# A change to a kernel

A Trainium2 kernel in raw Bass. Each change is traced through the code before it is run; then its result is given, and at the end why.

## The inputs

From the reference program:

~~~python
kernel_name = 'mk_xattn_ffn_d2_seqx_r8_5e05f7'
~~~

The reference program's inputs, by name, type and shape:

~~~text
x: float32 [128, 64, 128]
ctx_1024: float32 [128, 64, 128]
mask_BxS2_bf0: bool [128, 64]
L0_xattn_Wq: float32 [128, 128]
L0_xattn_bq: float32 [128]
L0_xattn_Wk: float32 [128, 128]
L0_xattn_bk: float32 [128]
L0_xattn_Wv: float32 [128, 128]
L0_xattn_bv: float32 [128]
L0_xattn_Wo: float32 [128, 128]
L0_xattn_bo: float32 [128]
L0_ffn_norm_scale: float32 [128]
L0_ffn_gate_w: float32 [32, 128]
L0_ffn_gate_b: float32 [32]
L0_ffn_w1: float32 [32, 256, 128]
L0_ffn_b1: float32 [32, 256]
L0_ffn_w2: float32 [32, 128, 128]
L0_ffn_b2: float32 [32, 128]
L1_xattn_Wq: float32 [128, 128]
L1_xattn_bq: float32 [128]
L1_xattn_Wk: float32 [128, 128]
L1_xattn_bk: float32 [128]
L1_xattn_Wv: float32 [128, 128]
L1_xattn_bv: float32 [128]
L1_xattn_Wo: float32 [128, 128]
L1_xattn_bo: float32 [128]
L1_ffn_gate_w: float32 [8, 128]
L1_ffn_w1: float32 [8, 352, 128]
L1_ffn_w3: float32 [8, 352, 128]
L1_ffn_w2: float32 [8, 128, 352]
~~~

## The kernel

This version passes the check below. Parts that the changes do not touch are left out, as marked.

~~~python
from contextlib import ExitStack
from functools import partial
import concourse.bass as bass
from concourse import mybir
F32 = mybir.dt.float32
BF16 = mybir.dt.bfloat16
F16 = mybir.dt.float16
I32 = mybir.dt.int32
U32 = mybir.dt.uint32
U8 = mybir.dt.uint8
ALU = mybir.AluOpType
ACT = mybir.ActivationFunctionType
AX = mybir.AxisListType
P = 128
B, S, D = 128, 64, 128
HEADS = 16
HD = D // HEADS
TOKENS = B * S
TILES = TOKENS // P
ITERS = TILES // 2
UNITS = 4
SCALE = float(HD) ** -0.5
EPS = 1e-5
MASKED = -1e30
E0, K0, F0 = 32, 4, 128
E1, K1, F1 = 8, 2, 352
F1_BLOCKS = [128, 128, 96]
GROUP = 4
FIXED = {"ident": P, "cos": S, "sin": S, "gate_w": E0 + E1, "max_to": 4 * S, "den_of": 64, "bias_t": 9, "head_of": 4,
# ... lines 30 to 40 stand in the diff
ARENA = 15904
ROW = D + 2 * K0
class Step:
    def __init__(self, m, c, base=0):
        self.m, self.c, self.base = m, c, base
        self.n = m * 2 + c
        self.half = m + c // 2
        self.par = c % 2
        self.g = self.n + base
    def at(self, k):
        return Step(self.m, self.c + k, self.base)
    def first(self, k):
        return isinstance(self.g, int) and self.g < k
class Quad(Step):
    def __init__(self, m4, c, base=0):
        super().__init__(m4 * 2, c, base)
        self.m4 = m4
        self.quad = c % 4
        self.fourth = m4 + c // 4
    def at(self, k):
        return Quad(self.m4, self.c + k, self.base)
# ... lines 62 to 68 stand in the diff
        def sem(name):
            return ctx.enter_context(nc.semaphore(name))
        bank = [ctx.enter_context(nc.psum_tensor(f"bank{i}", [P, 512], F32)) for i in range(8)]
        X = sb("X", [P, TILES, D])
        token_of_slot = sb("token_of_slot", [P, SLOT_TILES[0]], I32)
        W = sb("W", [P, E0 * 3 * F0])
        top = sb("top", [P, TILES, 8])
        top_at = sb("top_at", [P, TILES, 8], U32)
        wts = sb("wts", [P, TILES, K1])
# ... lines 78 to 83 stand in the diff
            at = sum(list(FIXED.values())[:list(FIXED).index(name)])
            return fixed[:, at:at + FIXED[name]]
        ident, cos, sin, gate_w, max_to, den_of, bias_t, head_of, gate_b = (
            part_of(n) for n in ("ident", "cos", "sin", "gate_w", "max_to", "den_of", "bias_t", "head_of", "gate_b"))
        bias_r = part_of("bias_r").rearrange("p (l d) -> p l d", l=2)
        before = sb("before", [P, P], BF16)
# ... lines 90 to 93 left out
        mask_rows = sb("mask_rows", [P, TILES, S], BF16)
# ... lines 95 to 103 left out
        def carve(width, dt=F32):
            lo = place[0]
            place[0] += width if dt in (F32, I32, U32) else (width + 1) // 2
            assert place[0] <= ARENA, place[0]
            v = arena[:, lo:place[0]]
            return v if dt == F32 else v.bitcast(dt)
# ... lines 110 to 118 left out
        expert_in = sem("expert_in")
        const_in, mask_in, wm_in = sem("const_in"), sem("mask_in"), sem("wm_in")
        b_in, b_moved = sem("b_in"), sem("b_moved")
        setup_dve, setup_pool = sem("setup_dve"), sem("setup_pool")
        mask_zero = sem("mask_zero")
        bv_wo = sem("bv_wo")
        bo_split = sem("bo_split")
        def setup():
# ... lines 127 to 132 left out
            parts = [carve(3 * F0, BF16)[0:E0] for _ in range(3)]
# ... lines 134 to 146 left out
            def store_bias_parts(sp):
                for n, moved in enumerate((1, 3, 4)):
                    sp.wait_ge(b_moved, moved)
                    sp.dma_start(bias_parts[n], parts[n]).then_inc(b_in, 16)
# ... lines 151 to 161 left out
            def convert(dve):
# ... lines 163 to 168 left out
                nc.vector.tensor_scalar(mask_rows[:].rearrange("b i s -> b (i s)"), mask_u8, MASKED, None,
                                        ALU.mult).then_inc(setup_dve, 1)
                dve.wait_ge(bv_wo, 1)
                nc.vector.tensor_tensor(bo_f.rearrange("p (l d) -> p l d", l=2),
                                        bank[0][:, 0:2 * D].rearrange("p (l d) -> p l d", l=2), bias_r,
                                        ALU.add).then_inc(bo_split, 1)
# ... lines 175 to 186 left out
                for c in (1, 2):
                    dve.wait_ge(bo_split, 5 + 2 * c)
                    for q in range(2):
                        nc.vector.scalar_tensor_tensor(bo3[q][:], bo_p[c][:, q * D:(q + 1) * D], ident[:, c:c + 1],
                                                       bo3[q][:], ALU.mult, ALU.add).then_inc(bo_split, 1)
                dve.wait_ge(b_in, 32)
                nc.vector.tensor_copy(parts[0], part_f).then_inc(b_moved, 1)
                dve.wait_ge(b_moved, 1)
                nc.vector.tensor_tensor(rest, part_f, parts[0], ALU.subtract).then_inc(b_moved, 1)
                dve.wait_ge(b_moved, 2)
                nc.vector.tensor_copy(parts[1], rest).then_inc(b_moved, 1)
                dve.wait_ge(b_moved, 3)
                nc.vector.tensor_tensor(parts[2], rest, parts[1], ALU.subtract).then_inc(b_moved, 1)
# ... lines 200 to 219 left out
        x_in = [sem(f"x_in{q}") for q in range(2)]
        ctx_in = [sem(f"ctx_in{q}") for q in range(2)]
        t_stored = [sem(f"t_stored{q}") for q in range(2)]
        gathered = [sem(f"gathered{q}") for q in range(2)]
        weights_out = sem("weights_out")
# ... lines 225 to 229 left out
        s = {n: sem(n) for n in names}
        def attention(layer):
# ... lines 232 to 250 left out
            gb = carve2(2 * K0 * D) if layer else None
# ... lines 252 to 272 left out
            with nc.Block() as block:
                @block.sync
                def _(sp):
                    def load(i):
# ... lines 277 to 279 left out
                        if not layer:
                            sp.dma_start(tiles(X, i), x_rows[:, bass.ds(i.n * 2, 2), :]).then_inc(x_in[q], 16)
                        sp.dma_start(ctx_t[q].rearrange("p (i d) -> p i d", i=2),
                                     ctx_rows[:, bass.ds(i.n * 2, 2), :]).then_inc(ctx_in[q], 16)
# ... lines 284 to 304 left out
                    for q in range(2):
                        sp.wait_ge(t_stored[q], 16 * (ITERS + base) // 2)
# ... lines 307 to 311 left out
                def _(pool):
                    def gather(i, k):
                        if k == 0 and i.n >= 2:
                            hold(pool, s["combined"], i.n - 1)
                        for j in range(2):
                            at, to = i.n * 2 + j, (j * K0 + k) * D
                            nc.gpsimd.indirect_dma_start(
                                out=gb[i.par][:, to:to + D], out_offset=None, in_=ys,
                                in_offset=bass.IndirectOffsetOnAxis(ap=slot[:, at, k:k + 1], axis=0),
                            ).then_inc(gathered[i.par], 16)
                    def scale_inputs(i):
                        ve, rs = small["ve_a"][i.par], small["rs_a"][i.par]
                        if not layer:
                            hold(pool, s["moments_a"], i.g + 1)
                            nc.gpsimd.tensor_scalar(ve, small["mv_a"][i.par].rearrange("p (i c) -> p i c", i=2)[:, :, 1],
                                                    EPS, None, ALU.add).then_inc(s["eps_a"], 1)
# ... lines 328 to 335 left out
                    def spread(i, dst, src, done):
                        nc.gpsimd.tensor_tensor(
# ... lines 338 to 340 left out
                            ALU.mult).then_inc(s[done], 1)
                    def scale_outputs(i):
# ... lines 343 to 347 left out
                        if not layer:
                            hold(pool, s["moments_r"], i.g + 1)
                            nc.gpsimd.tensor_scalar(ve[:, 2:4], var, 1.0 + EPS, EPS * EPS, ALU.mult, ALU.add)
                            nc.gpsimd.tensor_scalar(ve[:, 0:2], var, EPS, None, ALU.add).then_inc(s["pool_r"], 1)
                            nc.gpsimd.tensor_scalar(nm, mean, -1.0, None, ALU.mult).then_inc(s["mean_r"], 1)
# ... lines 353 to 356 left out
                        pool.wait_ge(s["mean_r"], i.n + 1 + 2 * ITERS if layer else i.n * 2 + 2)
# ... lines 358 to 414 left out
                def _(dve):
                    def stats(i, st, mv, stats_sem, moments_sem):
# ... lines 417 to 421 left out
                        hold(dve, s[stats_sem], i.g * 2 + 2)
# ... lines 423 to 425 left out
                        if layer:
                            hold(dve, s[moments_sem], i.g + 1)
                            moments = mv[q].rearrange("p (i c) -> p i c", i=2)
                            at_output = mv is small["mv_r"]
                            nc.vector.tensor_scalar(small["nm" if at_output else "nm_a"][q], moments[:, :, 0], -1.0, None,
                                                    ALU.mult).then_inc(s["neg_r" if at_output else "neg_a"], 1)
# ... lines 432 to 434 left out
                    def combine(i):
# ... lines 436 to 441 left out
                        nc.vector.tensor_tensor(tiles(X, i), tiles(X, i), rows_sum.rearrange("p (i d) -> p i d", i=2),
                                                ALU.add).then_inc(s["combined"], 1)
# ... lines 444 to 460 left out
                    def read_logits(i):
# ... lines 462 to 467 left out
                        else:
                            nc.vector.tensor_tensor(dst, src, gate_b[:].unsqueeze(1).broadcast_to([P, 2, E0]),
                                                    ALU.add).then_inc(s["logits"], 1)
# ... lines 471 to 483 left out
                    def divide(i):
# ... lines 485 to 488 left out
                        nc.vector.tensor_tensor(aoT[q], O_[:, 0:2 * D], rec, ALU.mult).then_inc(s["o_normed"], 1)
# ... lines 490 to 497 left out
                    def rotate(i):
# ... lines 499 to 501 left out
                        nc.vector.tensor_tensor(QKs[i.par], QKe, QKr, ALU.add).then_inc(s["rope"], 1)
                    def add_output(i):
                        hold(dve, s["wo_psum"], i.g + 1)
                        nc.vector.tensor_tensor(tiles(X, i), R_[:, 0:2 * D].rearrange("p (i d) -> p i d", i=2),
                                                tiles(X, i), ALU.add).then_inc(s["added"], 1)
# ... lines 507 to 559 left out
                def _(act):
# ... lines 561 to 582 left out
                    def place_values(i):
                        act.wait_ge(s["v_psum"], i.g + 1)
                        for u in range(2):
                            rows = slice(64 * u, 64 * u + 64)
# ... lines 587 to 592 left out
                    def expert_rows(i):
                        q = i.par
                        act.wait_ge(s["rstd_r"], i.g + 1)
                        if not i.first(2):
                            act.wait_ge(t_stored[q], 16 * (i.half + base // 2))
# ... lines 598 to 657 left out
                def _(pe):
                    tiles_rb = [(r, b) for b in range(2) for r in range(UNITS)]
                    def scores(i):
# ... lines 661 to 670 left out
                        if not layer:
                            for r, b in tiles_rb:
                                rows = slice(32 * r, 32 * r + 32)
# ... lines 674 to 679 left out
                        for w in range(2):
                            for r, b in tiles_rb:
                                rows = slice(32 * r, 32 * r + 32)
# ... lines 683 to 694 left out
                    def turned(i):
                        hold(pe, s["qbd"], i.g + 1)
                        if not layer:
                            for r, u in tiles_rb:
                                rows = slice(32 * r, 32 * r + 32)
                                nc.tensor.matmul(U_[r][64 * u:64 * u + 64, :], Mk[i.par][rows, 0:S], sel_of[rows, :],
                                                 start=True, stop=False, skip_group_check=True)
                        for sq in range(4):
                            for r, u in tiles_rb:
                                rows = slice(32 * r, 32 * r + 32)
# ... lines 705 to 712 left out
                        for j in range(2):
                            for r, u in tiles_rb:
                                rows = slice(32 * r, 32 * r + 32)
# ... lines 716 to 744 left out
                    def inputs(i):
                        q = i.par
                        pe.wait_ge(ctx_in[q], (i.half + i.base // 2 + 1) * 16)
# ... lines 748 to 859 left out
        chain = sem("chain")
        chained = [0]
        hot = sem("hot")
        ranks = sem("ranks")
        expo = sem("expo")
        at_least = sem("at_least")
        owner = sem("owner")
        slot_iota = sem("slot_iota")
        counted = sem("counted")
        def inverse_iotas(K, NT):
            return carve(NT * K, F16), carve(TILES // 4)
        def slots(layer):
            E, K = (2 * E1, K1) if layer else (E0, K0)
            NT = SLOT_TILES[layer]
            TE = TILES * E
            chunks = TE // 512
            place[0] = 0
            iota_s, ids = inverse_iotas(K, NT)
            oh = carve(TE * K, BF16)
            CT, POS = carve(TE), carve(TE)
            running = carve(TE + 1)
            INC, since = running[:, 1:TE + 1], running[:, 0:TE]
            TMP = CT
            iota_f, iota_e = carve(E), carve(E, BF16)
            at_b = carve(TILES * K * 4, BF16)
            top_slots = carve(TILES * 8)
            expw = carve(TILES * K)
            wsum = carve(TILES)
            wrec = carve(TILES)
            count = carve(E)
            count_i = carve(E, I32)
            padded = carve(E)
            pad_end = carve(E)
            shift = carve(E)
            diag = carve(E)
            my_end = carve(1)
            slot_f = carve(TILES * K)
# ... lines 897 to 900 left out
            ie = lambda v: v.rearrange("p (i e) -> p i e", e=E)
            ei = lambda v: v.rearrange("p (e i) -> p e i", e=E)
# ... lines 903 to 905 left out
            done_chunks = TILES * E0 // 512 if layer else 0
            w = 512 // E
            with nc.Block() as block:
                @block.gpsimd
                def _(pool):
                    nc.gpsimd.iota(iota_f, pattern=[[1, E]], base=0, channel_multiplier=0,
                                   allow_small_or_imprecise_dtypes=True).then_inc(slot_iota, 1)
                    nc.gpsimd.iota(start_of_tile, pattern=[[P, NT]], base=0, channel_multiplier=0,
                                   allow_small_or_imprecise_dtypes=True).then_inc(slot_iota, 1)
                    pool.wait_ge(hot, done_chunks + chunks)
                    nc.gpsimd.iota(iota_s, pattern=[[1, NT], [0, K]], base=0, channel_multiplier=0,
                                   allow_small_or_imprecise_dtypes=True).then_inc(slot_iota, 1)
                    nc.gpsimd.iota(ids, pattern=[[P, TILES // 4]], base=1, channel_multiplier=1,
                                   allow_small_or_imprecise_dtypes=True).then_inc(slot_iota, 1)
                @block.vector
                def _(dve):
                    def link(ins):
                        chained[0] += 1
                        ins.then_inc(chain, 1)
                        dve.wait_ge(chain, chained[0])
                    for k in range(K):
                        last = nc.vector.tensor_copy(
# ... lines 928 to 932 left out
                    link(nc.vector.tensor_tensor(ik(expw), top[:, :, 0:K],
                                                 top[:, :, 0:1].broadcast_to([P, TILES, K]), ALU.subtract))
                    dve.wait_ge(slot_iota, 4 * layer + 2)
                    link(nc.vector.tensor_copy(iota_e, iota_f))
# ... lines 937 to 950 left out
                    link(nc.vector.tensor_reduce(wsum, ik(expw), AX.X, ALU.add))
                    link(nc.vector.reciprocal(wrec, wsum))
                    link(nc.vector.tensor_tensor(w_k, ik(expw),
                                                 wrec.unsqueeze(2).broadcast_to([P, TILES, K]), ALU.mult))
                    weighed_at[0] = chained[0]
                    dve.wait_ge(counted, done_chunks + chunks)
                    link(nc.vector.tensor_tensor_scan(INC, ones_f[:].broadcast_to([P, TE]), CT, 0.0,
                                                      ALU.mult, ALU.add))
                    ends = ei(INC)[:, :, TILES - 1]
                    nc.vector.tensor_copy(count[:, 0:1], ends[:, 0:1])
                    link(nc.vector.tensor_tensor(count[:, 1:E], ends[:, 1:E], ends[:, 0:E - 1], ALU.subtract))
                    link(nc.vector.tensor_scalar(count_i, count, float(P - 1), None, ALU.add))
                    link(nc.vector.tensor_scalar(count_i, count_i, -P, None, ALU.bitwise_and))
# ... lines 964 to 969 stand in the diff
                    link(nc.vector.tensor_tensor(diag[0:E, :], pad_end[0:E, :], ident[0:E, 0:E], ALU.mult))
                    link(nc.vector.tensor_reduce(my_end[0:E, :], diag[0:E, :], AX.X, ALU.add))
                    nc.vector.tensor_scalar(ge[0:E, :], start_of_tile[0:E, :], my_end[0:E, :], None,
                                            ALU.is_ge).then_inc(at_least, 1)
                    link(nc.vector.tensor_tensor(ei(since), ei(since), shift.unsqueeze(2).broadcast_to([P, E, TILES]),
                                                 ALU.add))
                    for c in range(chunks):
                        last = nc.vector.tensor_tensor(ie(POS)[:, c * w:(c + 1) * w, :],
                                                       bank[c][:, :].rearrange("p (i e) -> p i e", e=E),
                                                       since.rearrange("p (e i) -> p i e", e=E)[:, c * w:(c + 1) * w, :],
                                                       ALU.add)
                    link(last)
                    if layer:
                        for k in range(K):
                            link(nc.vector.tensor_tensor(
# ... lines 985 to 996 left out
                    rows = 1 if layer else P
# ... lines 998 to 1010 left out
                def _(act):
                    act.wait_ge(chain, chained_before + 1)
# ... lines 1013 to 1023 left out
                def _(pe):
# ... lines 1025 to 1034 left out
                    rows = 1 if layer else P
                    nc.tensor.matmul(bank[7][0:rows, 0:NT], ones_b[0:E, 0:rows], ge[0:E, :], start=True, stop=True
                                     ).then_inc(owner, 1)
                if not layer:
                    @block.sync
                    def _(sp):
                        sp.wait_ge(chain, weighed_at[0])
                        sp.dma_start(ts_rows[:, :, D:ROW], pay[:]).then_inc(weights_out, 16)
        hots_high, hots_low = sem("hots_high"), sem("hots_low")
        scaled = sem("scaled")
        summed = sem("summed")
        split = sem("split")
        def invert(layer):
            K = K1 if layer else K0
            NT = SLOT_TILES[layer]
            PAIRS = TILES // 2
            QUARTER = TILES // 4
            base = layer * PAIRS
            place[0] = 0
            iota_s, ids = inverse_iotas(K, NT)
            high_i, low_i = carve(TILES * K, I32), carve(TILES * K, I32)
# ... lines 1056 to 1061 stand in the diff
                if not layer:
                    assert place[0] <= ARENA - b12_words
                    @block.sync
                    def _(sp):
                        sp.wait_ge(b_moved, 5)
                        sp.dma_start(b12[0:3], bias_parts).then_inc(b_in, 16)
# ... lines 1068 to 1070 left out
                @block.vector
                def _(dve):
                    nc.vector.tensor_scalar(ik(high_i), slot[:, :, 0:K], 7, None, ALU.arith_shift_right)
                    nc.vector.tensor_scalar(ik(low_i), slot[:, :, 0:K], P - 1, None, ALU.bitwise_and
                                            ).then_inc(split, 1)
                    dve.wait_ge(split, 2 * layer + 1)
# ... lines 1077 to 1082 stand in the diff
                            dve.wait_ge(summed, n + base - 2)
                        for part, w, hot, done in ((low, P, hot_low, hots_low), (high, NT, hot_high, hots_high)):
                            nc.vector.tensor_tensor(
                                hot[c].rearrange("p (i s k) -> p i s k", i=2, k=K),
                                iota_s[:, 0:w * K].rearrange("p (s k) -> p s k", k=K).unsqueeze(1)
# ... lines 1088 to 1097 stand in the diff
                            link(nc.vector.tensor_scalar(found, total[0][:, 0:NT], -1.0, None, ALU.add))
                        else:
                            link(nc.vector.tensor_scalar(offset, total[g][:, 0:NT], 1.0, float(g * QUARTER * P),
                                                         ALU.min, ALU.mult))
                            link(nc.vector.tensor_tensor(found, found, offset, ALU.add))
                            link(nc.vector.tensor_tensor(found, found, total[g][:, 0:NT], ALU.add))
                    nc.vector.tensor_scalar(token_of_slot[:, 0:NT], found, 0.0, None, ALU.max)
                @block.scalar
                def _(act):
# ... lines 1107 to 1109 left out
                    for n in range(PAIRS):
                        c = n % 3
                        act.wait_ge(hots_low, n + base + 1)
                        if n >= 3:
                            act.wait_ge(summed, n + base - 2)
                        for j in range(2):
                            at = (2 * n + j) % QUARTER
                            last = nc.scalar.activation(
                                by_id[c].rearrange("p (i k s) -> p i k s", i=2, k=K)[:, j, :, :],
                                hot_low[c].rearrange("p (i s k) -> p i k s", i=2, k=K)[:, j, :, :], ACT.Copy,
                                scale=ids[:, at:at + 1])
                        last.then_inc(scaled, 1)
                @block.tensor
                def _(pe):
                    for n in range(PAIRS):
                        c = n % 3
                        g, in_g = n // (QUARTER // 2), n % (QUARTER // 2)
                        pe.wait_ge(hots_high, n + base + 1)
# ... lines 1128 to 1139 stand in the diff
        e = {n: sem(n) for n in ("xt_psum", "xt", "h_psum", "clipped", "gated", "hidden", "ht_psum", "ht", "y_psum",
                                 "y", "own", "own_w", "weighed")}
        e1 = {n: sem(n) for n in ("h1_psum", "silu1", "hidden1", "ht1_psum", "ht1", "y1_psum")}
# ... lines 1143 to 1164 stand in the diff
            for k in range(K1):
                for j in range(2):
                    xt = X[:, 2 * n + j, :]
                    at = (j * K1 + k) * D
                    src = xt if k == 0 else res[r][:, j * D:(j + 1) * D]
                    last = nc.vector.scalar_tensor_tensor(
                        res[r][:, j * D:(j + 1) * D], gb[q][:, at:at + D],
                        wts[:, 2 * n + j, k:k + 1], src, ALU.mult, ALU.add)
                last.then_inc(final_sum, 1)
                if k < K1 - 1:
                    dve.wait_ge(final_sum, n * K1 + k + 1)
        def final_store(sp, n, res):
            sp.wait_ge(final_sum, (n + 1) * K1)
            sp.dma_start(out_rows[:, 2 * n:2 * n + 2, :],
                         res[n % 2].rearrange("p (i d) -> p i d", i=2)).then_inc(stored[n % 2], 16)
        def group_loop(eng, lo, hi, body):
            with eng.Fori(lo // 2, hi // 2) as m:
                for c in range(2):
                    body(m, c)
# ... lines 1184 to 1187 left out
        def gather(pool, n, XE, arrived):
            R = len(XE)
            for c in range(GROUP):
                nc.gpsimd.indirect_dma_start(
                    out=XE[n % R][:, c * ROW:(c + 1) * ROW], out_offset=None, in_=ts,
                    in_offset=bass.IndirectOffsetOnAxis(ap=token_of_slot[:, n * GROUP + c:n * GROUP + c + 1], axis=0),
                ).then_inc(arrived[n % R], 16)
        def store_results(sp, i, YE):
            sp.wait_ge(e["y"], i.g + 1)
            sp.dma_start(ys_rows[bass.ds(i.n, 1)].rearrange("a p c d -> p (a c) d"),
                         YE[i.par].rearrange("p (c d) -> p c d", c=GROUP)
                         ).then_inc(results_out[i.par], 16)
# ... lines 1200 to 1222 left out
        def transposed_rows(i, pe, XE, A_):
# ... lines 1224 to 1228 left out
            last.then_inc(e["xt_psum"], 1)
# ... lines 1230 to 1235 left out
        def experts0():
            groups = SLOT_TILES[0] // GROUP
            place[0] = 0
            XE = [carve(GROUP * ROW) for _ in range(4)]
            XT, GL, LN, HA, AT, YE = (carve2(GROUP * D) for _ in range(6))
# ... lines 1241 to 1245 left out
            with nc.Block() as block:
# ... lines 1247 to 1254 left out
                def _(sp):
                    group_loop(sp, 0, groups, lambda m, c: store_results(sp, Step(m, c), YE))
                    for q in range(2):
                        sp.wait_ge(results_out[q], 16 * groups // 2)
                @block.tensor
                def _(pe):
                    held = [ctx.enter_context(pe.register(f"experts{q}")) for q in range(2)]
                    def hidden(i, half, own):
                        if half == 0:
                            pe.wait_ge(e["xt"], i.g + 1)
                        if not i.first(2):
                            pe.wait_ge(e["clipped"], (i.g - 2) * 2 + half + 1)
# ... lines 1267 to 1311 left out
                def _(act):
                    def body(i, ahead, main, behind):
                        nx, pv = i.at(1), i.at(-1)
                        if ahead:
                            act.wait_ge(e["xt_psum"], nx.g + 1)
# ... lines 1317 to 1325 left out
                def _(dve):
                    def row_weights(i):
                        dve.wait_ge(slots_in[i.quad], (i.fourth + 1) * 16 * GROUP)
                        dve.nop(nofuse=True)
                        rows = XE[i.quad].rearrange("p (c f) -> p c f", c=GROUP)
# ... lines 1331 to 1338 left out
                        nc.vector.tensor_reduce(row_w[i.quad], ck(own_w), AX.X, ALU.add).then_inc(e["weighed"], 1)
                    def body(i, ahead, main, behind):
# ... lines 1341 to 1343 left out
                        if main:
                            for half in range(2):
                                dve.wait_ge(e["h_psum"], i.g * 2 + half + 1)
# ... lines 1347 to 1357 left out
                        if behind:
                            dve.wait_ge(e["y_psum"], pv.g + 1)
                            if not pv.first(2):
                                dve.wait_ge(results_out[pv.par], pv.half * 16)
                            dve.nop(nofuse=True)
                            nc.vector.tensor_tensor(YE[pv.par].rearrange("p (c d) -> p c d", c=GROUP),
                                                    Y_[:, :].rearrange("p (c d) -> p c d", c=GROUP),
                                                    row_w[pv.quad].unsqueeze(2).broadcast_to([P, GROUP, D]), ALU.mult
                                                    ).then_inc(e["y"], 1)
                    pipeline_in_quads(dve, groups, 0, body)
        def experts1():
            groups = SLOT_TILES[1] // GROUP
            base = SLOT_TILES[0] // GROUP
            place[0] = 0
            XE = [carve(GROUP * ROW) for _ in range(WIDE_RING)]
            XT, YE = (carve2(GROUP * D) for _ in range(2))
            SI, HM = carve2(F1), carve2(F1)
            AT = carve2(3 * P)
            gb = [carve(2 * K1 * D) for _ in range(SUM_RING)]
# ... lines 1377 to 1411 stand in the diff
                def every_tile(eng, body):
                    at = lambda k: Step(0, k, base)
                    body(at(-1), 2, False, False, False, True)
                    for n in range(groups):
                        for c in range(GROUP):
                            body(at(n), c, n > 0 or c > 0, n > 0 or c > 1, True, c == 2 and n < groups - 1)
                    body(at(groups), 0, True, True, False, False)
                    body(at(groups), 1, False, True, False, False)
                def tiles_of(eng, body):
                    at = lambda k: Step(0, k, base)
                    body(at(-1), 2, False, False, False, True)
                    for n in (0, 1):
                        for c in range(GROUP):
                            body(at(n), c, n > 0 or c > 0, n > 0 or c > 1, True, c == 2)
# ... lines 1426 to 1433 stand in the diff
                    body(at(groups), 1, False, True, False, False)
                def back(i, c, k):
                    return (i.at(-1), c - k + GROUP) if c < k else (i, c - k)
                @block.tensor
                def _(pe):
                    held = [ctx.enter_context(pe.register(f"experts_1_{q}")) for q in range(2)]
                    own = {}
                    def body(i, c, lag1, lag2, main, ahead):
                        if c == 0:
                            own[0] = digits(word_of(held[i.par]), E1) if main else None
                            own[1] = digits(word_of(held[i.at(-1).par]), E1) if lag1 else None
                        if main and c == 0:
                            hold(pe, e["xt"], i.g + 1)
                        if main:
                            r = c % 2
                            if not (isinstance(i.n, int) and i.n * GROUP + c < 2):
# ... lines 1450 to 1479 left out
                        if ahead:
                            nx = i.at(1)
                            pe.reg_load(held[nx.par], group_experts[0:1, bass.ds(nx.n, 1)])
                            pe.wait_ge(wide_in[nx.n % WIDE_RING], (nx.n // WIDE_RING + 1) * 16 * GROUP)
# ... lines 1484 to 1487 left out
                            last.then_inc(e["xt_psum"], 1)
                    every_tile(pe, body)
                @block.scalar
                def _(act):
                    def body(i, c, lag1, lag2, main, ahead):
# ... lines 1493 to 1503 left out
                        if ahead:
                            nx = i.at(1)
                            act.wait_ge(e["xt_psum"], nx.g + 1)
# ... lines 1507 to 1509 left out
                def _(dve):
                    def body(i, c, lag1, lag2, main, ahead):
                        if main:
                            dve.wait_ge(e1["silu1"], i.n * GROUP + c + 1)
                            nc.vector.tensor_tensor(HM[c % 2], H_[2 * (c % 2) + 1][:, 0:F1], SI[c % 2], ALU.mult
                                                    ).then_inc(e1["hidden1"], 1)
                        if lag2:
                            j, d = back(i, c, 2)
# ... lines 1518 to 1530 stand in the diff
        slots(0)
        invert(0)
        experts0()
        attention(1)
        chained_before = chained[0]
# ... lines 1536 to 1538 left out
def kernel(**inputs):
# ... lines 1540 to 1546 left out
    half = np.arange(D).reshape(HEADS, 2, HD // 2)[:, ::-1].reshape(-1)
# ... lines 1548 to 1565 left out
    arrays["casts"] = np.ascontiguousarray(np.concatenate(
        [np.triu(np.ones((P, P), np.float32), 1), seq_rows,
         (np.arange(P)[:, None] % 32 - 4 == np.arange(512)[None, :] // P).astype(np.float32)], axis=1))
    fixed = {"ident": np.eye(P), "cos": np.cos(angle), "sin": np.sin(angle) * sign,
             "gate_w": np.concatenate([i["L0_ffn_gate_w"].T, i["L1_ffn_gate_w"].T], axis=1),
# ... lines 1571 to 1573 left out
             "bias_t": np.stack([i["L0_xattn_bq"], i["L0_xattn_bk"], i["L1_xattn_bq"], i["L1_xattn_bk"],
                                 i["L1_xattn_bq"][half], i["L1_xattn_bk"][half], i["L0_xattn_bv"], i["L1_xattn_bv"],
                                 i["L0_ffn_norm_scale"]], axis=1),
             "head_of": np.arange(P)[:, None] // HD % 4 == np.arange(4)[None, :],
             "gate_b": np.broadcast_to(i["L0_ffn_gate_b"], (P, E0)),
             "bias_r": np.broadcast_to(np.concatenate([i["L0_xattn_bo"], i["L1_xattn_bo"]]), (P, 2 * D))}
    arrays["fixed"] = np.ascontiguousarray(np.concatenate([fixed[n].astype(np.float32) for n in FIXED], axis=1))
    args = {n: nc.dram_tensor("in_" + n, v.shape, mybir.dt.from_np(v.dtype), kind="ExternalInput").ap()
            for n, v in arrays.items()}
# ... lines 1583 to 1589 stand in the diff
~~~

## The check

Each version is built for the chip and then run in the instruction-level simulator with its race detector on. The run must end, and the outputs must be finite and agree with the reference within bounds. A version can fail by a data race, a semaphore race, a deadlock, NaN or inf, wrong values, a read of memory that it has not written, or a refusal by the build. The simulator fills memory that was never written with NaN and refuses most reads of bytes that still belong to an earlier tile.

## Change 1, to the kernel above

~~~diff
--- before.py
+++ after.py
@@ -30,11 +30,14 @@
          "gate_b": E0, "bias_r": 2 * D}
 FLAG = 65536
 SLOT_TILES = [TOKENS * K0 // P + E0, TOKENS * K1 // P + 2 * E1]
-EARLY = 44
-EARLY_GROUPS = (EARLY * K1 + E1) // GROUP
-ADDS_FROM = EARLY_GROUPS + 1
+EARLY = 52
+EARLY_TILES = EARLY * K1 + E1
+EARLY_GROUPS = EARLY_TILES // GROUP
+FIRST_ADD = EARLY_TILES + 6
 WIDE_RING = 12
-SUM_RING = 4
+SUM_RING = 6
+LOADS_AHEAD = 5
+assert TILES - EARLY <= 2 * SUM_RING
 RING = 4
 STORE_LAG = 6
 LIMIT = 7.0
@@ -62,7 +65,7 @@
 def hold(eng, sem, value):
     eng.wait_ge(sem, value)
     eng.nop(nofuse=True)
-def build(nc, a, out, ts, ys, bias_parts):
+def build(nc, a, out, ts, ys, yt, bias_parts):
     with ExitStack() as ctx:
         def sb(name, shape, dt=F32):
             return ctx.enter_context(nc.sbuf_tensor(name, shape, dt))
@@ -78,6 +81,7 @@
         pay = sb("pay", [P, TILES, 2 * K0])
         tile_e = sb("tile_e", [P, SLOT_TILES[0]])
         slot = sb("slot", [P, TILES, K0], I32)
+        row_of_slot = slot[:].rearrange("p i k -> p (i k)")[:, 0:SLOT_TILES[1]]
         group_experts = sb("group_experts", [1, SLOT_TILES[0] // GROUP], I32)
         fixed = sb("fixed", [P, sum(FIXED.values())])
         def part_of(name):
@@ -964,6 +968,11 @@
                     link(nc.vector.tensor_copy(padded, count_i))
                     link(nc.vector.tensor_tensor_scan(pad_end, ones_f[:].broadcast_to([P, E]), padded, 0.0,
                                                       ALU.mult, ALU.add))
+                    if layer:
+                        late_by = my_end
+                        link(nc.vector.tensor_scalar(late_by, pad_end[:, E1 - 1:E1], -1.0, float(EARLY_TILES * P),
+                                                     ALU.mult, ALU.add))
+                        link(nc.vector.tensor_scalar(pad_end[:, E1:E], pad_end[:, E1:E], late_by, None, ALU.add))
                     link(nc.vector.tensor_tensor(shift, pad_end, padded, ALU.subtract))
                     link(nc.vector.tensor_tensor(shift, shift, ends, ALU.subtract))
                     link(nc.vector.tensor_tensor(shift, shift, count, ALU.add))
@@ -1056,6 +1065,8 @@
             high, low = carve(TILES * K, F16), carve(TILES * K, F16)
             hot_low, by_id, hot_high = ([carve(2 * K * w, F16) for _ in range(3)] for w in (P, P, NT))
             offset, found = carve(NT), carve(NT)
+            in_quarter, second = carve(NT), carve(NT)
+            unused = carve(2)
             total = bank[0:4]
             ik = lambda v: v.rearrange("p (i k) -> p i k", k=K)
             with nc.Block() as block:
@@ -1077,6 +1088,25 @@
                     nc.vector.tensor_copy(high, high_i)
                     nc.vector.tensor_copy(low, low_i).then_inc(split, 1)
                     dve.wait_ge(split, 2 * layer + 2)
+                    def link(ins):
+                        chained[0] += 1
+                        ins.then_inc(chain, 1)
+                        dve.wait_ge(chain, chained[0])
+                    def add_quarter(g):
+                        dve.wait_ge(summed, base + (g + 1) * QUARTER // 2)
+                        of = [bank[4 * k + g][:, 0:NT] for k in range(K1)]
+                        if g == 0:
+                            nc.vector.tensor_scalar(second, of[1], 1.0, None, ALU.min)
+                            link(nc.vector.tensor_copy(found, of[0]))
+                            link(nc.vector.tensor_tensor(found, found, of[1], ALU.add))
+                        else:
+                            nc.vector.scalar_tensor_tensor(second, of[1], 1.0, second, ALU.min, ALU.add)
+                            link(nc.vector.tensor_copy(in_quarter, of[0]))
+                            link(nc.vector.tensor_tensor(in_quarter, in_quarter, of[1], ALU.add))
+                            link(nc.vector.tensor_scalar(offset, in_quarter, 1.0, float(g * QUARTER * P),
+                                                         ALU.min, ALU.mult))
+                            link(nc.vector.tensor_tensor(in_quarter, in_quarter, offset, ALU.add))
+                            link(nc.vector.tensor_tensor(found, found, in_quarter, ALU.add))
                     for n in range(PAIRS):
                         c = n % 3
                         if n >= 3:
@@ -1088,10 +1118,24 @@
                                 .broadcast_to([P, 2, w, K]),
                                 ik(part)[:, 2 * n:2 * n + 2, :].unsqueeze(2).broadcast_to([P, 2, w, K]),
                                 ALU.is_equal).then_inc(done, 1)
-                    def link(ins):
-                        chained[0] += 1
-                        ins.then_inc(chain, 1)
-                        dve.wait_ge(chain, chained[0])
+                        if layer and n > QUARTER // 2 and n % (QUARTER // 2) == 1:
+                            add_quarter(n // (QUARTER // 2) - 1)
+                    if layer:
+                        add_quarter(3)
+                        nc.vector.tensor_scalar(token_of_slot[:, 0:NT], found, -1.0, 0.0, ALU.add, ALU.max)
+                        for h, end in enumerate((EARLY, TILES)):
+                            link(nc.vector.tensor_scalar(unused[:, h:h + 1], ids[:, 0:1], float(2 * end * P + 1), None,
+                                                         ALU.add))
+                        parts = ((0, slice(0, EARLY_TILES)), (1, slice(EARLY_TILES, NT)))
+                        for h, at in parts:
+                            link(nc.vector.tensor_scalar(offset[:, at], found[:, at], 0.5, unused[:, h:h + 1],
+                                                         ALU.is_lt, ALU.mult))
+                        link(nc.vector.scalar_tensor_tensor(offset, found, 2.0, offset, ALU.mult, ALU.add))
+                        link(nc.vector.tensor_tensor(offset, offset, second, ALU.add))
+                        for h, at in parts:
+                            nc.vector.tensor_scalar(row_of_slot[:, at], offset[:, at], float(-2 - h * 2 * EARLY * P),
+                                                    None, ALU.add)
+                        return
                     for g in range(4):
                         dve.wait_ge(summed, base + (g + 1) * QUARTER // 2)
                         if g == 0:
@@ -1128,12 +1172,13 @@
                         pe.wait_ge(scaled, n + base + 1)
                         for j in range(2):
                             for k in range(K):
+                                of_k = k if layer else 0
                                 last = nc.tensor.matmul(
-                                    total[g][:, 0:NT],
+                                    bank[4 * of_k + g][:, 0:NT],
                                     by_id[c].rearrange("p (i k s) -> p i k s", i=2, k=K)[:, j, k, :],
                                     hot_high[c].rearrange("p (i s k) -> p i s k", i=2, k=K)[:, j, :, k],
-                                    start=in_g == 0 and j == 0 and k == 0,
-                                    stop=in_g == QUARTER // 2 - 1 and j == 1 and k == K - 1)
+                                    start=in_g == 0 and j == 0 and (layer == 1 or k == 0),
+                                    stop=in_g == QUARTER // 2 - 1 and j == 1 and (layer == 1 or k == K - 1))
                         last.then_inc(summed, 1)
         slots_in = [sem(f"slots_in{q}") for q in range(4)]
         results_out = [sem(f"results_out{q}") for q in range(2)]
@@ -1143,22 +1188,20 @@
         final_in = [sem(f"final_in{q}") for q in range(SUM_RING)]
         wide_in = [sem(f"wide_in{q}") for q in range(WIDE_RING)]
         final_sum = sem("final_sum")
+        scattered = [sem(f"scattered{q}") for q in range(2)]
+        rows_early = yt[0][0:2 * EARLY * P, :].rearrange("(i p k) d -> p i (k d)", p=P, k=K1)
+        rows_late = yt[1][0:2 * (TILES - EARLY) * P, :].rearrange("(i p k) d -> p i (k d)", p=P, k=K1)
         stored = [sem(f"stored{q}") for q in range(2)]
         out_rows = out.rearrange("b s d -> (b s) d").rearrange("(i p) d -> p i d", p=P)
-        def final_gather(pool, n, gb):
+        def final_load(sp, n, gb):
             q = n % SUM_RING
             if n >= SUM_RING:
-                hold(pool, final_sum, (n - SUM_RING + 1) * K1)
-            for j in range(2):
-                for k in range(K1):
-                    at = (j * K1 + k) * D
-                    nc.gpsimd.indirect_dma_start(
-                        out=gb[q][:, at:at + D], out_offset=None, in_=ys,
-                        in_offset=bass.IndirectOffsetOnAxis(ap=slot[:, 2 * n + j, k:k + 1], axis=0),
-                    ).then_inc(final_in[q], 16)
+                sp.wait_ge(final_sum, (n - SUM_RING + 1) * K1)
+            rows = rows_early[:, 2 * n:2 * n + 2, :] if n < EARLY // 2 else rows_late[:, 2 * n - EARLY:2 * n - EARLY + 2, :]
+            sp.dma_start(gb[q].rearrange("p (i f) -> p i f", i=2), rows).then_inc(final_in[q], 16)
         def final_add(dve, n, gb, res):
             q, r = n % SUM_RING, n % 2
-            dve.wait_ge(final_in[q], (n // SUM_RING + 1) * 16 * 2 * K1)
+            dve.wait_ge(final_in[q], (n // SUM_RING + 1) * 16)
             if n >= 2:
                 dve.wait_ge(stored[r], n // 2 * 16)
             dve.nop(nofuse=True)
@@ -1377,35 +1420,39 @@
             res = carve2(2 * D)
             A_, H_, C_, Y_ = bank[0], bank[1:5], bank[5], bank[6:8]
             with nc.Block() as block:
-                steps = lambda n: range(2 * (n - ADDS_FROM), 2 * (n - ADDS_FROM) + 2) if n >= ADDS_FROM else ()
-                overlapped = 2 * (groups - ADDS_FROM)
+                def scatter(pool, n):
+                    hold(pool, e["y"], n + base + 1)
+                    half = int(n >= EARLY_GROUPS)
+                    for c in range(GROUP):
+                        at = n * GROUP + c
+                        nc.gpsimd.indirect_dma_start(
+                            out=yt[half], out_offset=bass.IndirectOffsetOnAxis(ap=row_of_slot[:, at:at + 1], axis=0),
+                            in_=YE[n % 2][:, c * D:(c + 1) * D], in_offset=None,
+                        ).then_inc(scattered[n % 2], 16)
                 @block.gpsimd
                 def _(pool):
+                    for n in range(WIDE_RING):
+                        gather(pool, n, XE, wide_in)
                     for n in range(groups):
-                        if n >= WIDE_RING:
-                            hold(pool, e["xt_psum"], n + base - WIDE_RING + 1)
-                        gather(pool, n, XE, wide_in)
-                    for r in range(2):
-                        pool.wait_ge(results_out[r], 16 * (EARLY_GROUPS + base) // 2)
-                    pool.nop(nofuse=True)
-                    for n in range(EARLY // 2):
-                        final_gather(pool, n, gb)
-                    for r in range(2):
-                        pool.wait_ge(results_out[r], 16 * (groups + base) // 2)
-                    pool.nop(nofuse=True)
-                    for n in range(EARLY // 2, ITERS):
-                        final_gather(pool, n, gb)
+                        scatter(pool, n)
+                        if n + WIDE_RING < groups:
+                            hold(pool, e["xt_psum"], n + base + 1)
+                            gather(pool, n + WIDE_RING, XE, wide_in)
                 @block.sync
                 def _(sp):
-                    group_loop(sp, 0, ADDS_FROM - 1, lambda m, c: store_results(sp, Step(m, c, base), YE))
-                    store_results(sp, Step(0, ADDS_FROM - 1, base), YE)
-                    for n in range(ADDS_FROM, groups):
-                        for k in steps(n):
-                            final_store(sp, k, res)
-                        store_results(sp, Step(0, n, base), YE)
                     for q in range(2):
-                        sp.wait_ge(results_out[q], 16 * (groups + base) // 2)
-                    for n in range(overlapped, ITERS):
+                        sp.wait_ge(scattered[q], 16 * GROUP * EARLY_GROUPS // 2)
+                    for n in range(LOADS_AHEAD):
+                        final_load(sp, n, gb)
+                    for n in range(EARLY // 2):
+                        if n + LOADS_AHEAD < EARLY // 2:
+                            final_load(sp, n + LOADS_AHEAD, gb)
+                        final_store(sp, n, res)
+                    for q in range(2):
+                        sp.wait_ge(scattered[q], 16 * GROUP * groups // 2)
+                    for n in range(EARLY // 2, ITERS):
+                        final_load(sp, n, gb)
+                    for n in range(EARLY // 2, ITERS):
                         final_store(sp, n, res)
                     for q in range(2):
                         sp.wait_ge(stored[q], 16 * ITERS // 2)
@@ -1426,8 +1473,8 @@
                     def whole(m, n):
                         for c in range(GROUP):
                             body(Step(m, n, base), c, True, True, True, c == 2)
-                    group_loop(eng, 2, ADDS_FROM - 1, whole)
-                    for n in range(ADDS_FROM - 1, groups):
+                    group_loop(eng, 2, EARLY_GROUPS, whole)
+                    for n in range(EARLY_GROUPS, groups):
                         for c in range(GROUP):
                             body(at(n), c, True, True, True, c == 2 and n < groups - 1)
                     body(at(groups), 0, True, True, False, False)
@@ -1518,13 +1565,12 @@
                             if d == GROUP - 1:
                                 dve.wait_ge(e1["y1_psum"], j.n + 1)
                                 if not (isinstance(j.n, int) and j.n < 2):
-                                    dve.wait_ge(results_out[j.par], (j.half + base // 2) * 16)
+                                    dve.wait_ge(scattered[j.par], j.half * 16 * GROUP)
                                 nc.vector.tensor_copy(YE[j.par], Y_[j.par][:, :]).then_inc(e["y"], 1)
-                        if isinstance(i.n, int) and i.n < groups and c == GROUP - 1:
-                            for k in steps(i.n):
-                                final_add(dve, k, gb, res)
+                        if main and isinstance(i.n, int) and i.n * GROUP + c >= FIRST_ADD:
+                            final_add(dve, i.n * GROUP + c - FIRST_ADD, gb, res)
                     tiles_of(dve, body)
-                    for n in range(overlapped, ITERS):
+                    for n in range(groups * GROUP - FIRST_ADD, ITERS):
                         final_add(dve, n, gb, res)
         attention(0)
         chained_before = chained[0]
@@ -1583,7 +1629,9 @@
     out = nc.dram_tensor("out_x", (B, S, D), F32, kind="ExternalOutput").ap()
     ts = nc.dram_tensor("expert_rows", (TOKENS, ROW), F32, kind="Internal").ap()
     ys = nc.dram_tensor("slot_results", (SLOT_TILES[0] * P, D), F32, kind="Internal").ap()
+    yt = [nc.dram_tensor(f"token_results{h}", (2 * n * P + P, D), F32, kind="Internal").ap()
+          for h, n in enumerate((EARLY, TILES - EARLY))]
     parts = nc.dram_tensor("bias_parts", (3, E0, 3 * F0), BF16, kind="Internal").ap()
-    build(nc, args, out, ts, ys, parts)
+    build(nc, args, out, ts, ys, yt, parts)
     r = run(nc, [{"in_" + n: v for n, v in arrays.items()}], core_ids=[0])
     return r.results[0]["out_x"]
~~~

### Trace

1. Hunks in order.
- Constants: EARLY 44→52, EARLY_TILES, EARLY_GROUPS, FIRST_ADD, SUM_RING 4→6, LOADS_AHEAD.
- `build` takes `yt`; `row_of_slot` views the first 144 columns of `slot`.
- `slots(1)` shifts the late half's `pad_end`, with `late_by` on `my_end`.
- `invert` carves `in_quarter`, `second` and `unused`, moves `link`, adds `add_quarter`, and computes `token_of_slot` and `row_of_slot`. Its layer-1 matmuls use banks 0-3 for k=0 and 4-7 for k=1.
- `final_load` on sync replaces `final_gather`; `final_in` is awaited at 16 per round; `scattered` is new.
- `experts1`: Pool scatters YE into `yt`, sync loads and stores, DVE waits on `scattered`, and one final add follows each tile from FIRST_ADD.
- `kernel` allocates two `yt` tensors.

2. Constants. TILES=64 and ITERS=32; SLOT_TILES are 288 and 144, so layer 1 has 36 groups and base 72. EARLY_TILES = 52*2+8 = 112, EARLY_GROUPS = 28, FIRST_ADD = 118. The assertion reads 12 <= 12. `group_loop(eng, 2, 28, whole)` runs m=1..13 (n=2..27), then n=28..35 are static. No tile is skipped.

3. Slot layout. `late_by` = 112*128 − pad_end[7]. Early slots need at most 104+8 tiles, so it is not negative. Late ends reach at most (112+24+8)*128 = 144*128, exactly NT. `shift` is formed after the change, so positions follow it. A gap tile sees eight early ends passed and counts as expert 8. How that count becomes a weight index is left out. Each new op is linked, and `my_end` is rewritten only afterwards.

4. Space. `invert(0)`: 576+16+512+256+1536+1536+3456+576, plus the new 578, is 9042 words. The declaration of `b12_words` is left out. Three rows of 32*384 bf16 would take 6144, leaving a limit of 9760. `experts1`: 6528+2048+1408+768+3072+512 = 14336 of 15904 if the carve2 buffers are F32. Both fit on those readings.

5. Matmul accumulation. In layer 1 each k has its own bank, with `start` at in_g=0, j=0 and `stop` at in_g=7, j=1. The Trainium skill's PSUM page says a first matmul clears bits over its whole bank; no two open groups share a bank here. Layer 0 reduces to the old expressions.

6. Can `add_quarter` stall or collide? At n=9 it waits for base+8 with hots 0..9 already issued, so PE can finish pairs 0..7. DVE then reads banks 0 and 4 while PE writes 1 and 5. n=17 and n=25 behave alike, and g=3 comes after the loop. Every op has at most one PSUM tensor. The unlinked `second` write precedes linked ops on the FIFO VectorE queue. That closes it.

7. Row arithmetic. `found` = t+1, or 0 when unused; `second` is 1 for k=1. A used slot gives 2(t+1)+k−2 = 2t+k, less 13312 in the late half. Unused: `unused` = 2*end*128+2+p, giving 13312+p or 3072+p. The tensors have 13440 and 3200 rows, so every index is in bounds. Values are small integers, exact in fp32 and converted to I32. `found` keeps both k slots because they are different slots of the same token.

8. Does `row_of_slot` overwrite live slot numbers? `invert(1)` reads `slot` only into high_i and low_i, closed by `dve.wait_ge(split, 2 * layer + 1)`. The old final gather that needed `slot` is gone, and attention(1)'s gather is earlier.

9. Pool. Gathers 0..11 go out; then scatter(n) holds `e["y"]` at n+73, and gather n+12 holds xt_psum at n+73, equal to the old n+base−WIDE_RING+1 for that gather. The last gather follows scatter(23). Group n's results need only groups up to n+1, well inside the ring, so no cycle forms.

10. YE reuse. Group 2's copy waits `scattered[0]` at 1*64, meaning all four scatters of group 0. For c=0, at(-1) gives par 1 and half m−1, correct for n=2m−1. Group 28's scatters cannot supply sync's threshold 16*4*28/2 = 896 early, because the copy of group 28 itself waits for 28/2*64 = 896.

11. Loads and adds. `(i p k) d -> p i (k d)` puts row 2t+k at (j*K1+k)*D, as the add reads it. All 13312 early rows are written by groups 0..27, and the loads exclude the spare rows. Group 27 is copied at tile 113, before add 0 after tile 118, so add 0 needs only Pool and sync. Loads 0..4 are prefetched; load 6 in trip 1 waits final_sum=2, already met by store 0. Add 2 needs store 0, issued in trip 0. Tiles 118..143 yield adds 0..25, exactly the early half. Loads 26..31 wait up to final_sum=52, add 25; stores follow, and adds 28 on need stores from 26. No circular wait.

12. `final_in`: one load per slot per round, so (n//6+1)*16 is the full count. `gb` reuse is covered by `sp.wait_ge(final_sum, (n - SUM_RING + 1) * K1)`.

13. Scatter overlap. Used rows are unique over all scatters. Can unused rows collide? Within one DMA, p makes each row distinct. Across DMAs, two tiles with partition 127 unused both write row 13312+127; the four scatters of one group have no wait between them, and adjacent groups are not ordered either. The Trainium skill's DMA page says same-queue DMAs are unordered. No load names those rows, so values are safe. A detector tracking these indirect destinations could report a write-write race. The printed lines do not show how it treats dynamic rows, so the point stays open.

14. Separate `yt` tensors keep late scatters away from early loads; late loads follow `scattered` at 1152. All old `results_out` waits of layer 1 went with its store_results calls.

15. Weighing: addresses, counters, banks and buffer reuse close. The riskiest access is the scatter into `yt`; its real rows are covered by the 896 and 1152 waits. The open point is unordered writes to spare rows that are never read. The forecast is a pass, with a data race as the main alternative.

Verdict before the run: it passes the check (chance of passing: 66 in 100).

### Result

The version failed with a data race.

~~~text
RaceCondition: Single-core race (core 0)
WRITE(token_results0) without proper synchronization with prior op WRITE(token_results0) that updates scattered0 to 896, but this WRITE only waited on scattered0 >= 832. Both are SDMA packets (numbered per (queue, engine) ring, over the whole run, in the order their producers registered them): prior is packet #795 on SWDGE queue 0 (qPoolDynamic) engine 0; current is packet #796 on SWDGE queue 0 (qPoolDynamic) engine 0: same ring (engine 0), but no packet from #795 up to (not including) #796 carries DMB or WB, and a bit on the later packet itself orders nothing before it. Remedy: DMB or WB on t [cut]
Prior Instruction I-13846 :  PL DMACopy out=[dt.float32@token_results0_set:[[128, 13440], [1, 128]]] in=[dt.float32@arena_set+7936:[[15904, 128], [1, 128]], dt.int32@slot_set+107:[[256, 128], [1, 1]], R[Pool_last_index_13844]] queue=qPoolDynamic mode=Copy oob_is_err=True cce_op=AluOpType.bypass single_packet=False ant_dge_precooked=False  update:S[scattered0]+=16
Current Instruction I-13851 :  PL DMACopy out=[dt.float32@token_results0_set:[[128, 13440], [1, 128]]] in=[dt.float32@arena_set+8064:[[15904, 128], [1, 128]], dt.int32@slot_set+108:[[256, 128], [1, 1]], R[Pool_last_index_13849]] queue=qPoolDynamic mode=Copy oob_is_err=True cce_op=AluOpType.bypass single_packet=False ant_dge_precooked=False  update:S[scattered1]+=16
~~~

## Trying a fix

Step 13 found it: tiles 107 and 108 (`slot_set+107`, `+108`, groups 26 and 27) share a spare row; the later scatter waited for 832, not 896. Spare rows must differ over eight consecutive tiles; YE reuse orders tiles eight apart. The late half needs the same.

~~~diff
--- before.py
+++ after.py
@@ -1067,5 +1067,6 @@
             offset, found = carve(NT), carve(NT)
             in_quarter, second = carve(NT), carve(NT)
-            unused = carve(2)
+            spare = 2 * GROUP
+            unused = carve(2 * spare)
             total = bank[0:4]
             ik = lambda v: v.rearrange("p (i k) -> p i k", k=K)
@@ -1125,10 +1126,14 @@
                         nc.vector.tensor_scalar(token_of_slot[:, 0:NT], found, -1.0, 0.0, ALU.add, ALU.max)
                         for h, end in enumerate((EARLY, TILES)):
-                            link(nc.vector.tensor_scalar(unused[:, h:h + 1], ids[:, 0:1], float(2 * end * P + 1), None,
-                                                         ALU.add))
+                            link(nc.vector.tensor_scalar(unused[:, h * spare:(h + 1) * spare], ids[:, 0:spare],
+                                                         float(2 * end * P + 1), None, ALU.add))
                         parts = ((0, slice(0, EARLY_TILES)), (1, slice(EARLY_TILES, NT)))
                         for h, at in parts:
-                            link(nc.vector.tensor_scalar(offset[:, at], found[:, at], 0.5, unused[:, h:h + 1],
-                                                         ALU.is_lt, ALU.mult))
+                            link(nc.vector.scalar_tensor_tensor(
+                                offset[:, at].rearrange("p (g c) -> p g c", c=spare),
+                                found[:, at].rearrange("p (g c) -> p g c", c=spare), 0.5,
+                                unused[:, h * spare:(h + 1) * spare].unsqueeze(1).broadcast_to(
+                                    [P, (at.stop - at.start) // spare, spare]),
+                                ALU.is_lt, ALU.mult))
                         link(nc.vector.scalar_tensor_tensor(offset, found, 2.0, offset, ALU.mult, ALU.add))
                         link(nc.vector.tensor_tensor(offset, offset, second, ALU.add))
@@ -1630,5 +1635,5 @@
     ts = nc.dram_tensor("expert_rows", (TOKENS, ROW), F32, kind="Internal").ap()
     ys = nc.dram_tensor("slot_results", (SLOT_TILES[0] * P, D), F32, kind="Internal").ap()
-    yt = [nc.dram_tensor(f"token_results{h}", (2 * n * P + P, D), F32, kind="Internal").ap()
+    yt = [nc.dram_tensor(f"token_results{h}", (2 * n * P + 2 * GROUP * P, D), F32, kind="Internal").ap()
           for h, n in enumerate((EARLY, TILES - EARLY))]
     parts = nc.dram_tensor("bias_parts", (3, E0, 3 * F0), BF16, kind="Internal").ap()
~~~

`ids[:, j]` holds 128j+p+1, so eight consecutive tiles get separate spare rows. A row returns only after eight tiles, when `e["y"]` already carries the wait for group n-2. The halves split into 14 and 4 runs of eight. Indices end at 14335 and 4095, inside 14336 and 4096 rows. `unused` adds 14 words, to 9056. The risk is a later fault in the untried loads and final adds. Chance of passing: 85 in 100.

The patched version passed the check.

The pass confirms that the double write is gone, in both halves together, and that the loads and final adds behind it also pass; the patched version was not run on a chip. The patch cures the fault: scatters with no wait between them now name different spare rows. It adds no wait and gives up no overlap, only 896 more rows in each `yt` tensor. It relies on two YE buffers.

## Why change 1 failed

Two DMA writes to one row need a completion wait between them, even in one ring; the Trainium skill's DMA page gives order only through the completion semaphore. Before the change, layer 1 wrote through `store_results`, where each group had its own rows of `ys`. The overlap is real on a chip, but `rows_early` and `rows_late` stop before the spare rows, so no output would change.

The trace in hindsight. Step 13 reached the fault: two tiles "both write row 13312+127" and "adjacent groups are not ordered". It then left the point open because a detector might not follow indirect destinations, and step 15 let "never read" outweigh it. The check as stated fails on a data race, with no exemption for bytes that nobody reads, so an unordered double write was already a failure. The missing order could be read from the code: `scatter` has no wait among its four DMAs and only `hold(pool, e["y"], n + base + 1)` before each group.

Step 6 closed the unlinked `second` write by "FIFO". Queue order is not completion, and the Trainium skill's VectorE page gives stale same-engine reads with no wait. Intervening linked ops separate that write from its next read; the message does not blame it, and the patched version leaves it as it was.

To carry over. When padding or unused slots are scattered to a dump area, compute the rows for two DMAs with no completion wait between them: rows that repeat across such DMAs are a write-write race for this check, even if nothing reads them.
